# A change to a kernel

A Trainium2 kernel in raw Bass for eight cores. Each change is traced through the code before it is run; then its result is given, and at the end why.

## The inputs

From the reference program:

~~~python
kernel_name = 'mk_adaln_d1_jaxref_1024_7c2897'
def setup_inputs(seed: int = 0):
    np.random.seed(seed)
    _w = jnp.asarray
    def _L0_attn_setup():
        import jax, jax.numpy as jnp
        import numpy as np
        B, L, D = (4, 4096, 1024)
        NEG_BIG = -1e+30
        def log_g(x):
            return jnp.where(x >= 0.0, jnp.log(jax.nn.relu(x) + 0.5), -jax.nn.softplus(-x))
        key = jax.random.key(seed)
        ks = jax.random.split(key, 4)
        std = np.sqrt(2.0 / D)
        x = jax.random.normal(ks[0], (B, L, D), dtype=jnp.float32)
        W_f = jax.random.normal(ks[1], (D, D), dtype=jnp.float32) * std
        W_i = jax.random.normal(ks[2], (D, D), dtype=jnp.float32) * std
        W_h = jax.random.normal(ks[3], (D, D), dtype=jnp.float32) * std
        b_f = jnp.zeros((D,), dtype=jnp.float32)
        b_i = jnp.zeros((D,), dtype=jnp.float32)
        b_h = jnp.zeros((D,), dtype=jnp.float32)
        return {'x': x, 'W_f': W_f, 'b_f': b_f, 'W_i': W_i, 'b_i': b_i, 'W_h': W_h, 'b_h': b_h}
    _L0_attn_in = _L0_attn_setup()
    def _L0_ffn_setup():
        import jax, jax.numpy as jnp
        import numpy as np
        QB = 127.0
        EPS = 1e-05
        def _ste(x, q):
            return x + jax.lax.stop_gradient(q - x)
        def bitlinear(x, W, b):
            w_scale = jnp.clip(jnp.mean(jnp.abs(W)), EPS, None)
            Wq = _ste(W, jnp.clip(jnp.round(W / w_scale), -1.0, 1.0) * w_scale)
            x_scale = jnp.clip(jnp.max(jnp.abs(x), axis=-1, keepdims=True), EPS, None)
            xq = _ste(x, jnp.clip(jnp.round(x * (QB / x_scale)), -QB - 1.0, QB) * (x_scale / QB))
            return jnp.einsum('bnd,hd->bnh', xq, Wq) + b
        key = jax.random.key(seed)
        k0, k1, k2 = jax.random.split(key, 3)
        B, N, D = (8, 4096, 1024)
        H = int(D * 4.0)
        x = jax.random.normal(k0, (B, N, D), dtype=jnp.float32)
        W1 = jax.random.normal(k1, (H, D), dtype=jnp.float32) * 0.02
        b1 = jnp.zeros((H,), dtype=jnp.float32)
        W2 = jax.random.normal(k2, (D, H), dtype=jnp.float32) * 0.02
        b2 = jnp.zeros((D,), dtype=jnp.float32)
        return {'x': x, 'W1': W1, 'b1': b1, 'W2': W2, 'b2': b2}
    _L0_ffn_in = _L0_ffn_setup()
    _L0_c = _w((lambda *s: np.random.randn(*s).astype(np.float32) * 0.05)(8, 1024))
    _L0_wmod = _w((lambda *s: np.random.randn(*s).astype(np.float32) * 0.05)(1024, 6 * 1024) * (1024 ** -0.5))
    _d = {
        "L0_attn_x": _L0_attn_in["x"],
        "L0_attn_W_f": _L0_attn_in["W_f"],
        "L0_attn_b_f": _L0_attn_in["b_f"],
        "L0_attn_W_i": _L0_attn_in["W_i"],
        "L0_attn_b_i": _L0_attn_in["b_i"],
        "L0_attn_W_h": _L0_attn_in["W_h"],
        "L0_attn_b_h": _L0_attn_in["b_h"],
        "L0_ffn_W1": _L0_ffn_in["W1"],
        "L0_ffn_b1": _L0_ffn_in["b1"],
        "L0_ffn_W2": _L0_ffn_in["W2"],
        "L0_ffn_b2": _L0_ffn_in["b2"],
        "L0_c": _L0_c,
        "L0_wmod": _L0_wmod,
    }
    _x0 = _d["L0_attn_x"]
    _d["L0_attn_x"] = jax.random.normal(jax.random.fold_in(jax.random.key(seed), 1), (8, 2048, 1024), dtype=_x0.dtype)
    del _x0
    return _d
~~~

## The kernel

This version passes the check below. Parts that the changes do not touch are left out, as marked.

~~~python
import numpy as np
import concourse.bass as bass
import concourse.mybir as mybir
from concourse.bass_utils import run_bass_kernel_spmd
F32 = mybir.dt.float32
BF16 = mybir.dt.bfloat16
F16 = mybir.dt.float16
FP8 = mybir.dt.float8e4
U16 = mybir.dt.uint16
AF = mybir.ActivationFunctionType
ALU = mybir.AluOpType
AX = mybir.AxisListType
B, L, D, HID = 8, 2048, 1024, 4096
KC = D // 128
HC = HID // 128
# ... lines 16 to 22 stand in the diff
EPS_Q = 1e-5
QB = 127.0
MAGIC = 12582912.0
class Count:
    def __init__(self):
        self.n = 0
# ... lines 29 to 38 stand in the diff
    jobs = [("mod", j) for j in range(PRE, 24)]
    n, m = 0, 24
    for half in range(1, 7):
        for c in ABS_PLAN[half]:
            if c == "m":
                jobs.append(("mod", m))
                m += 1
            else:
                jobs.append(("abs", 0, n))
                n += 1
    jobs += [("tern", 0, i) for i in range(32)]
# ... lines 50 to 73 stand in the diff
        last[s] = n
    return slots, count, prev
SLOT, SLOT_N, SLOT_PREV = slot_table()
def bank_users():
    users = [("st", 0, 0), ("st", 0, 1)]
    for q in range(4 * 2 * T):
        users += [("mix", q, gi) for gi in range(3)]
# ... lines 81 to 87 stand in the diff
        if q == 8 * 3 + 7:
            users += [("bc", 0), ("bc", 1)]
    return users
USERS = bank_users()
def ffn2_order():
    return [(2 * ph + t, 4 * half + d) for ph in range(2) for half in range(2)
            for t in range(2) for d in range(4)]
F2ORDER = ffn2_order()
def bank_pos(*user):
    return USERS.index(user)
def build_nc():
    nc = bass.Bass("TRN2", target_bir_lowering=False)
    def din(name, shape, dt=F32):
        return nc.dram_tensor(name, shape, dt, kind="ExternalInput").ap()
# ... lines 102 to 116 left out
    RG = [sb("RG%d" % i, [128, 1024], F32) for i in range(5)]
    R = sb("R", [128, 44 * 1024], BF16)
    CPF = sb("CPF", [128, 68], F32)
# ... lines 120 to 134 left out
    GB = sb("GB", [128, KC], F32)
    GBW = sb("GBW", [128, KC], F32)
    B2G = sb("B2G", [128, KC], F32)
    TMPa = sb("TMPa", [128, KC], F32)
# ... lines 139 to 144 left out
    WSV = sb("WSV", [128, 2], F32)
# ... lines 146 to 155 left out
    def kib(a, b):
        return R[:, a * 512:b * 512]
    def mw(e):
        return kib(6 * e, 6 * e + 6)
    G = [kib(48, 56).bitcast(F32), kib(56, 64).bitcast(F32)]
    S = [kib(64, 72).bitcast(F32), SX[:]]
    LT = [kib(72, 80).bitcast(F32), kib(80, 88).bitcast(F32)]
    PRM = [W1Q[:, i * 4096:(i + 1) * 4096].bitcast(F32) for i in range(5)]
    PRM += [kib(48 + 4 * i, 52 + 4 * i).bitcast(F32) for i in range(10)]
    H1 = [kib(0, 32), kib(32, 64)]
    ET = [kib(64, 68).bitcast(F32), kib(68, 72).bitcast(F32)]
    MX, AB = kib(72, 74), kib(74, 76)
    OT = [kib(76, 78).bitcast(F32), kib(78, 80).bitcast(F32)]
    W2S = [kib(80, 84).bitcast(FP8), kib(84, 88).bitcast(FP8),
           kib(64, 68).bitcast(FP8), kib(68, 72).bitcast(FP8)]
    CBG = kib(76, 80).bitcast(F32)
# ... lines 172 to 177 stand in the diff
    PS = [PSALL[:, i * NT:(i + 1) * NT] for i in range(8)]
    BFV, BIV, BHV = CPF[:, 0:8], CPF[:, 8:16], CPF[:, 16:24]
    B1V, B2V = CPF[:, 24:56], CPF[:, 56:64]
    for col, val in ((64, EPS_LN), (65, -0.5), (66, -MAGIC), (67, 0.0)):
        nc.const_aps.register(F32, val, CPF[:, col:col + 1])
    def sem(name):
        return nc.alloc_semaphore(name)
    sCN = sem("consts")
    sON = sem("ones")
    sX = [sem("x_tile%d" % t) for t in range(T)]
    sMW = [sem("mw%d" % e) for e in range(KC)]
    sRing = [sem("ring%d" % i) for i in range(RING)]
    sWs = [sem("w2q_store%d" % i) for i in range(4)]
    sWl = [sem("w2q_load%d" % i) for i in range(4)]
# ... lines 192 to 196 left out
    sMod = sem("mod_done")
# ... lines 198 to 206 left out
    sMix = sem("mix_mm")
# ... lines 208 to 218 left out
    sTq = sem("tern_sign")
# ... lines 220 to 225 left out
    sXq = sem("x_quant")
# ... lines 227 to 229 left out
    sHq = sem("h_quant")
# ... lines 231 to 240 left out
    def wide(ap, n):
        return ap.rearrange("p (n c) -> p n c", n=n)
    def rep(ap, n):
        return ap.unsqueeze(1).to_broadcast([128, n, NT])
    def slot(s):
        return MODC[:, s * 8:(s + 1) * 8]
    def ring_slot(n):
        return RG[SLOT[n]]
    def ring_wait(E, n):
        E.wait_ge(sRing[SLOT[n]], 16 * SLOT_N[n])
    def item_abs(m, i):
        return job_index("keep" if m == 1 and i < KEPT else "abs", m, i)
    def item_tern(m, i):
        return job_index("keep" if m == 1 and i < KEPT else "tern", m, i)
# ... lines 255 to 261 stand in the diff
            return
        job = JOBS[p]
        if job[0] == "mod":
            E.wait_ge(sMod, job[1] + 1)
        elif job[0] in ("tern", "keep"):
            E.wait_ge(sTq, 32 * job[1] + job[2] + 1)
        else:
            wait_abs(E, job[1], job[2])
    def wait_abs(E, m, i):
        if m == 1:
            E.wait_ge(sAbA, ABS_KIND.count("a") + (i - KEPT) % 32 + 1)
        elif ABS_KIND[i] == "a":
            E.wait_ge(sAbA, ABS_KIND[:i + 1].count("a"))
        else:
# ... lines 276 to 278 left out
    def wait_bank_free(E, *user):
# ... lines 280 to 285 left out
        elif u[0] == "st" and u[2] == 0:
            E.wait_ge(sMn, u[1] + 1)
        elif u[0] == "st":
            E.wait_ge(sVr, u[1] + 1)
        elif u[0] == "abs":
            E.wait_ge(sWsc, 1)
        elif u[0] == "tp":
# ... lines 293 to 300 left out
    def sync_program(E):
        def load_item(n):
            wait_ring_free(E, n)
            E.dma_start(out=ring_slot(n), in_=job_source(n)).then_inc(sRing[SLOT[n]], 16)
        def store_out(n):
            t, d = F2ORDER[n]
            E.wait_ge(sO2, n + 1)
            E.dma_start(out=out_img[d][:, t * NT:(t + 1) * NT],
                        in_=OT[n % 2]).then_inc(sOD[n % 2], 16)
        def load_w2q(d):
            E.wait_ge(sF2, 13 + d if d < 4 else 17 + d)
            if d in (2, 3):
                E.wait_ge(sGe, 128)
            E.wait_ge(sWs[d % 4], 32)
            E.dma_start(out=W2S[d % 4], in_=w2qd[d]).then_inc(sWl[d % 4], 16)
# ... lines 316 to 332 stand in the diff
        for n in range(16, 20):
            store_out(n)
        for n in range(20, 24):
            load_w2q(n - 16)
            store_out(n)
        for n in range(24, 32):
            store_out(n)
        E.wait_ge(sOD[0], 16 * (T * KC // 2))
        E.wait_ge(sOD[1], 16 * (T * KC // 2))
    def gpsimd_program(E):
        E.dma_start(out=wide(xt(0), KC), in_=wide(xL[0], KC)).then_inc(sX[0], 16)
        E.memset(ONB[:], 1.0)
        E.memset(ONF[:], 1.0).then_inc(sON, 1)
        for e in range(3):
            E.dma_start(out=mw(e), in_=wmx[e]).then_inc(sMW[e], 16)
        E.wait_ge(sPr[11], 16)
        E.dma_start(out=mw(3), in_=wmx[3]).then_inc(sMW[3], 16)
# ... lines 350 to 352 left out
        E.dma_start(out=wide(xt(1), KC), in_=wide(xL[1], KC)).then_inc(sX[1], 16)
        for e in range(6, KC):
            E.dma_start(out=mw(e), in_=wmx[e]).then_inc(sMW[e], 16)
        ring_wait(E, job_index("mod", 20))
        E.dma_start(out=wide(xt(2), KC), in_=wide(xL[2], KC)).then_inc(sX[2], 16)
        E.wait_ge(sMix, 3 * 10)
        E.dma_start(out=wide(xt(3), KC), in_=wide(xL[3], KC)).then_inc(sX[3], 16)
        def tern_round(m, i):
            n = item_tern(m, i)
            ring_wait(E, n)
            E.wait_ge(sWsc, m + 1)
            E.tensor_scalar(ring_slot(n), ring_slot(n), WSI[:, m:m + 1], MAGIC,
                            ALU.mult, ALU.add).then_inc(sTm, 1)
        def store_w2q(d):
            E.wait_ge(sTq, 32 + 4 * (d + 1))
# ... lines 368 to 373 stand in the diff
            if d >= 1:
                store_w2q(d - 1)
        store_w2q(KC - 1)
    def tensor_program(E):
        def stats(n, src):
            slot_sq = SQ if n < 5 else HS[(n % 4) % 2]
            b0, b1 = (bank("st", n, 0), bank("st", n, 1)) if n < 5 else (PS[6], PS[7])
            if n < 5:
                wait_bank_free(E, "st", n, 0)
            for k in range(KC):
                E.matmul(b0[:, :], ONB[:], ch(src, k), start=(k == 0), stop=(k == KC - 1))
            if n < 5:
                wait_bank_free(E, "st", n, 1)
            E.wait_ge(sSq, 2 * n + 2)
# ... lines 388 to 391 left out
        def abs_sum(m):
            b = bank("abs") if m == 0 else PS[6]
            if m == 0:
                wait_bank_free(E, "abs")
# ... lines 396 to 415 left out
        def mix_group(q):
# ... lines 417 to 419 left out
            for gi in range(2 if q == 2 else 0, 3):
# ... lines 421 to 428 left out
                i.then_inc(sMix, 1)
        def mix_first():
            def part(q, gi, k):
# ... lines 432 to 436 left out
                if k == KC - 1:
                    i.then_inc(sMix, 1)
# ... lines 439 to 454 left out
        def ffn1_pair(t, p):
# ... lines 456 to 464 left out
            if t == 0:
                E.wait_ge(sTq, 2 * p + 2)
            if p == 0:
                E.wait_ge(sXq, 2 * (t + 1))
# ... lines 469 to 475 left out
        def ffn2_group(n):
# ... lines 477 to 481 left out
            if n < 16:
                E.wait_ge(sTq, 32 + 4 * (d + 1))
            else:
                E.wait_ge(sWl[d % 4], 16 * (1 + d // 4))
            for kc in range(HC):
                if d == 0 and kc % 4 == 0:
                    E.wait_ge(sHq, 8 * t + kc // 4 + 1)
                i = E.matmul(ffn2_bank(n)[:, :], W2S[d % 4][:, kc * 128:(kc + 1) * 128],
                             ch(H1[t % 2], kc), start=(kc == 0), stop=(kc == HC - 1))
            i.then_inc(sF2, 1)
        E.wait_ge(sON, 1)
        E.wait_ge(sX[0], 16)
        stats(0, xt(0))
        mix_first()
        for q in range(2, 8 * T):
            t, e = q // 8, q % 8
            mix_group(q)
# ... lines 499 to 505 stand in the diff
                abs_sum(0)
                max_transposes(0)
        scale_bcast(0)
        for p in range(NP):
            ffn1_pair(0, p)
            if p == 1:
# ... lines 512 to 522 stand in the diff
            if p == 1:
                E.wait_ge(sBv, 2)
                max_transposes(2)
            if p == 3:
                scale_bcast(2)
            if p == 11:
                E.wait_ge(sBv, 3)
                abs_sum(1)
        for n in range(16):
            ffn2_group(n)
            if n == 0:
                E.wait_ge(sWsc, 2)
                max_transposes(3)
# ... lines 536 to 545 left out
            if n == 9:
                scale_bcast(4)
            if n == 10:
                E.wait_ge(sBv, 5)
                E.wait_ge(sX2, 32)
                stats(7, xt(3))
        for p in range(NP):
            ffn1_pair(2, p)
            if p == 0:
                E.wait_ge(sMn, 8)
                E.wait_ge(sVr, 8)
                max_transposes(5)
            if p == 2:
# ... lines 559 to 568 stand in the diff
            if n == 16:
                E.wait_ge(sBv, 7)
                max_transposes(7)
            if n == 17:
                scale_bcast(7)
    def scalar_program(E):
        ca = Count()
        E.dma_start(out=CPF[:], in_=cpack).then_inc(sCN, 16)
        E.dma_start(out=IDF[:], in_=idn).then_inc(sCN, 16)
        E.wait_ge(sCN, 48)
        E.activation(CBC, CBC, AF.Silu).then_inc(sSil, 1)
        def squares(n, half, src):
            slot_sq = SQ if n < 5 else HS[(n % 4) % 2]
            if 1 <= n < 5:
                E.wait_ge(sSt, n)
            E.activation(ch(slot_sq, 4 * half, 4), src, AF.Square).then_inc(sSq, 1)
        def mean(n):
            E.wait_ge(sSt, n + 1)
            if n >= 1:
                E.wait_ge(sNa, n)
            b = bank("st", n, 0) if n < 5 else PS[6]
            E.activation(MB[:], b[:, :], AF.Identity, scale=1.0 / D)
            E.activation(MSQ[:], b[:, :], AF.Square, scale=1.0 / D).then_inc(sMn, 1)
        def rstd(n):
            E.wait_ge(sVr, n + 1)
            E.activation(MSQ[:], MSQ[:], AF.Ln, bias=EPS_LN).then_inc(sA, ca.up())
            E.wait_ge(sA, ca.n)
            E.activation(RB[:], MSQ[:], AF.Exp, scale=-0.5).then_inc(sRs, 1)
        def evac(q):
# ... lines 598 to 600 left out
            E.wait_ge(sMix, 3 * q + 1)
            E.activation(ch(S[h % 2], i), bank("mix", q, 0)[:, :], AF.Softplus, scale=-1.0,
                         bias=NBF[:, e:e + 1]).then_inc(sEvA, 1)
            E.wait_ge(sMix, 3 * q + 2)
# ... lines 605 to 608 left out
            E.wait_ge(sMix, 3 * q + 3)
# ... lines 610 to 615 left out
        def abs_item(m, i):
            n = item_abs(m, i)
            ring_wait(E, n)
            keep = JOBS[n][0] == "keep"
            if keep and i >= 2:
                wait_abs(E, 1, i - 2)
            E.activation(AJ[i % 2] if keep else ring_slot(n), ring_slot(n), AF.Abs,
                         accum_out=ABS[m][:, i:i + 1]).then_inc(sAbA, 1)
        def tern_sign(m, i):
            n = item_tern(m, i)
            E.wait_ge(sTm, 32 * m + i + 1)
            if m == 0:
                if i == 20:
                    E.wait_ge(sCb, 1)
                dst = W1Q[:, i * 1024:(i + 1) * 1024]
            else:
                d = i // 4
                dst = W2S[d % 4][:, (i % 4) * 1024:(i % 4 + 1) * 1024]
                if i % 4 == 0:
                    E.wait_ge(sX2, 32)
                    wait_abs(E, 1, KEPT - 1)
                    if d >= 2:
                        E.wait_ge(sGe, 64)
                    if d >= 4:
                        E.wait_ge(sF2, d + 1)
                        E.wait_ge(sWs[d % 4], 16)
            E.activation(dst, ring_slot(n), AF.Sign, bias=-MAGIC,
                         saturate=False).then_inc(sTq, 1)
# ... lines 644 to 670 left out
        mean(0)
        rstd(0)
        n_abs = 0
        n_tern = 0
        for h in range(2 * T):
            t, s = h // 2, h % 2
            for i in range(4):
                evac(4 * h + i)
                if h == 1 and i == 0:
                    gate_sig(0)
                    E.wait_ge(sX[1], 16)
                    squares(1, 0, xt(1, 0, 4))
                    squares(1, 1, xt(1, 4, 4))
                if t in (1, 2) and s == 0 and i in (0, 2):
                    if i == 0:
                        E.wait_ge(sX[t + 1], 16)
                    squares(t + 1, i // 2, xt(t + 1, 2 * i, 4))
                if h == 5 and i in (0, 2):
# ... lines 689 to 696 stand in the diff
                        rstd(1)
                    if t in (1, 2) and s == 1:
# ... lines 699 to 704 stand in the diff
                    if h in ABS_MID:
                        n_abs = abs_sums(n_abs, ABS_MID[h])
# ... lines 707 to 734 stand in the diff
            if p < 10:
                if p == 6:
                    E.wait_ge(sX2, 32)
                abs_item(1, (KEPT + 12 + 2 * p) % 32)
                abs_item(1, (KEPT + 13 + 2 * p) % 32)
            if p == 3:
                scale_evac(2, BS2[0], B127[:])
# ... lines 742 to 753 stand in the diff
        rstd(6)
        for n in range(16, 32):
            tern_sign(1, n)
        scale_evac(4, BS1[0], B127X)
        E.wait_ge(sTq, 64)
        E.wait_ge(sX2, 32)
        squares(7, 0, xt(3, 0, 4))
        squares(7, 1, xt(3, 4, 4))
        mean(7)
        rstd(7)
        for p in range(NP):
            gelu_pair(2, p)
            if p == 2:
# ... lines 767 to 773 stand in the diff
        q_ = Count()
        def small(i):
            i.then_inc(sV, q_.up())
        def settle():
            E.wait_ge(sV, q_.n)
        E.wait_ge(sCN, 48)
        small(E.tensor_scalar(NBF[:], BFV, -1.0, None, ALU.mult))
        small(E.tensor_scalar(NBI[:], BIV, -1.0, None, ALU.mult))
        small(E.tensor_scalar(BHP[:], BHV, 0.5, None, ALU.add))
        small(E.tensor_copy(IDB[:], IDF[:]))
        def mod_col(j):
            if j < 2 * KC and MOD_ORDER.index(j) < PRE:
                E.wait_ge(sPr[MOD_ORDER.index(j)], 16)
                w = PRM[MOD_ORDER.index(j)]
            else:
                ring_wait(E, job_index("mod", j))
                w = ring_slot(job_index("mod", j))
            c = CBG if j >= 40 else CBC
            E.scalar_tensor_tensor(w[:], w[:], 1.0, c, ALU.mult, ALU.mult,
                                   accum_out=MODC[:, j:j + 1]).then_inc(sMod, 1)
        def var(n):
            E.wait_ge(sMn, n + 1)
            b = bank("st", n, 1) if n < 5 else PS[7]
            E.scalar_tensor_tensor(MSQ[:], b[:, :], 1.0 / D, MSQ[:], ALU.mult,
                                   ALU.subtract).then_inc(sVr, 1)
        def norm_sub(n, half, src):
            buf = HS[(n % 4) % 2]
            E.wait_ge(sRs, n + 1)
            small(E.tensor_tensor(wide(ch(buf, 4 * half, 4), 4), wide(src, 4), rep(MB, 4),
                                  ALU.subtract))
        def norm_mul(n, half, last):
            buf = HS[(n % 4) % 2]
            settle()
            i = E.tensor_tensor(wide(ch(buf, 4 * half, 4), 4), wide(ch(buf, 4 * half, 4), 4),
                                rep(RB, 4), ALU.mult)
            if last:
                i.then_inc(sNa, 1)
            else:
                small(i)
        def affine(n, k, mul, add, done):
# ... lines 814 to 827 stand in the diff
            E.tensor_tensor(S[h % 2], S[h % 2], LT[h % 2], ALU.subtract).then_inc(sD, 1)
        def gate_v(h):
            g = G[h % 2]
            E.wait_ge(sTh, h + 1)
            small(E.tensor_tensor(g, g, LT[h % 2], ALU.max))
            settle()
            small(E.scalar_tensor_tensor(g, S[h % 2], 1.0, g, ALU.subtract, ALU.mult))
        def gate_scan(h):
            t, e = h // 2, 4 * (h % 2)
            settle()
            for i in range(4):
                g = ch(G[h % 2], i)
                init = 0.0 if t == 0 else KL[:, e + i:e + i + 1]
                c = E.tensor_tensor_scan(g, ch(S[h % 2], i), g, init, ALU.mult, ALU.add)
                if i < 3:
                    small(c)
            c.then_inc(sSc, 1)
            if t < 3:
                E.wait_ge(sSc, h + 1)
                small(E.tensor_copy(KL[:, e:e + 4], wide(G[h % 2], 4)[:, :, NT - 1]))
        def gate_x2(h):
# ... lines 849 to 852 left out
            settle()
            for i in range(4):
                x = xt(t, e + i)
                E.scalar_tensor_tensor(x, ch(G[h % 2], i), GAN[:, e + i:e + i + 1], x, ALU.mult,
                                       ALU.add).then_inc(sX2, 1)
        def abs_item(i):
            n = item_abs(0, i)
            ring_wait(E, n)
            E.tensor_reduce(ABS[0][:, i:i + 1], ring_slot(n), AX.X, ALU.add,
                            apply_absolute_value=True).then_inc(sAbD, 1)
        def abs_total(m):
# ... lines 864 to 866 left out
            else:
                wait_abs(E, m, KEPT - 1)
            E.tensor_reduce(ASUM[:, m:m + 1], ABS[m][:], AX.X, ALU.add).then_inc(sAsum, 1)
        def w_scale(m):
            E.wait_ge(sAmm, m + 1)
            b = bank("abs") if m == 0 else PS[6]
            small(E.tensor_scalar(WSV[:, m:m + 1], b[:, 0:1], 1.0 / (HID * D), EPS_Q,
                                  ALU.mult, ALU.max))
            settle()
            E.reciprocal(WSI[:, m:m + 1], WSV[:, m:m + 1]).then_inc(sWsc, 1)
        mc_ = Count()
        def combine(c, mx):
            settle()
# ... lines 880 to 883 left out
        def scales(c, m):
            E.wait_ge(sTp, c + 1)
            if c >= 1:
                E.wait_ge(sBc, c)
            b = bank("tp") if c == 0 else PS[6]
            small(E.tensor_reduce(STM[:], wide(b, 4), AX.X, ALU.max))
            settle()
            small(E.tensor_scalar(STM[:], STM[:], EPS_Q, None, ALU.max))
            settle()
            small(E.reciprocal(STR[:], STM[:]))
            settle()
            small(E.tensor_scalar(VB[:], STR[:], QB, None, ALU.mult))
            settle()
            small(E.reciprocal(STR[:], VB[:]))
            small(E.tensor_tensor(wide(DGB, 4), IDB[:].unsqueeze(1).to_broadcast([128, 4, 128]),
                                  VB[:].unsqueeze(2).to_broadcast([128, 4, 128]), ALU.mult))
            settle()
            if m == 0:
                small(E.tensor_scalar(STR[:], STR[:], WSV[:, 0:1], None, ALU.mult))
                settle()
            E.tensor_tensor(wide(DGF[c], 4), IDF[:].unsqueeze(1).to_broadcast([128, 4, 128]),
                            STR[:].unsqueeze(2).to_broadcast([128, 4, 128]),
                            ALU.mult).then_inc(sDg, 1)
        def quant(buf, k, b127, done):
            c = wide(ch(buf, k, 4), 4)
            c16 = wide(ch(buf, k, 4).bitcast(F16), 4)
            small(E.tensor_tensor(c16, c, rep(b127, 4), ALU.mult))
            settle()
            E.tensor_scalar(c, c16, MAGIC, -MAGIC, ALU.add, ALU.add).then_inc(done, 1)
        def h2_norm(n, half):
            t = n - 4
            norm_sub(n, half, xt(t, 4 * half, 4))
            norm_mul(n, half, half == 1)
            if half == 0:
                settle()
            else:
                E.wait_ge(sNa, n + 1)
            for k in range(4 * half, 4 * half + 4):
                affine(n, k, CB1, slot(3), sH2)
        def magnitude(dst, src):
            small(E.tensor_scalar(dst.bitcast(U16), src.bitcast(U16), 0x7FFF, None,
                                  ALU.bitwise_and))
        def h2_max(n):
# ... lines 927 to 930 left out
            settle()
            magnitude(LMX[:], ch(buf, 0, 2))
            for k in (2, 4, 6):
                settle()
                magnitude(tmp, ch(buf, k, 2))
                settle()
                small(E.tensor_tensor(LMX[:], LMX[:], tmp, ALU.max))
        def x_quant(t, c):
            E.wait_ge(sBv, c + 1)
            quant(HS[t % 2], 0, B127X, sXq)
            quant(HS[t % 2], 4, B127X, sXq)
        def ffn1_evac(t, p):
# ... lines 943 to 945 left out
                E.wait_ge(sGe, 2 * (g - 1))
            if g in (32, 33):
                E.wait_ge(sF2, 16)
                E.wait_ge(sWs[g % 2 + 2], 32)
            E.tensor_tensor(wide(ET[g % 2], 2), wide(PSALL[:, 1024 * (g % 3):1024 * (g % 3) + 1024], 2),
                            rep(BS1[t % 2], 2), ALU.mult).then_inc(sE1, 1)
        def h_mag(t, p):
            E.wait_ge(sGe, 2 * (NP * t + p + 1))
            settle()
            if p == 0:
                E.wait_ge(sMc, mc_.n)
            magnitude(MX if p == 0 else AB, ch(H1[t % 2], 2 * p, 2))
        def h_max(t, p):
# ... lines 959 to 964 stand in the diff
            ffn1_evac(t, p)
            if p >= 2:
                h_max(t, p - 2)
        def ffn1_rest(t):
            for p in (NP - 2, NP - 1):
                h_mag(t, p)
                h_max(t, p)
        def h_quant(t, c, k):
            if k == 0:
                E.wait_ge(sBv, c + 1)
            quant(H1[t % 2], 4 * k, B127, sHq)
        def out_evac(n):
            t, d = F2ORDER[n]
# ... lines 978 to 981 left out
            E.scalar_tensor_tensor(o, ffn2_bank(n)[:, :], GBW[:, d:d + 1], BS2[t % 2][:],
                                   ALU.mult, ALU.mult).then_inc(sO1, 1)
            E.wait_ge(sO1, n + 1)
            E.scalar_tensor_tensor(o, xt(t, d), B2G[:, d:d + 1], o, ALU.add,
                                   ALU.add).then_inc(sO2, 1)
        def plan(h, lo, hi):
            d = sum(ABS_PLAN[k].count("a") + ABS_PLAN[k].count("d") for k in range(1, h))
            m = 24 + sum(ABS_PLAN[k].count("m") for k in range(1, h))
            for n, c in enumerate(ABS_PLAN[h]):
                if c == "m":
                    if lo <= n < hi:
                        mod_col(m)
                    m += 1
                else:
                    if c == "d" and lo <= n < hi:
                        abs_item(d)
                    d += 1
        def ln1_norm(n):
            for half in range(2):
                norm_sub(n, half, xt(n, 4 * half, 4))
                norm_mul(n, half, half == 1)
                if half == 0:
                    settle()
                else:
                    E.wait_ge(sNa, n + 1)
                for k in range(4 * half, 4 * half + 4):
                    affine(n, k, CA1, slot(0), sHh)
        def h0_chunk(k):
            E.wait_ge(sMod, 2 * k + 2)
            small(E.tensor_scalar(CA1[:, k:k + 1], slot(1)[:, k:k + 1], 1.0, None, ALU.add))
# ... lines 1012 to 1028 stand in the diff
        for h in range(1, 2 * T):
            t, s = h // 2, h % 2
            gate_sub(h - 1)
            if h == 1:
                gate_v(0)
                gate_scan(0)
                var(1)
                for j in range(16, 18):
                    mod_col(j)
                ln1_norm(1)
                for j in range(18, 24):
                    mod_col(j)
                E.wait_ge(sMod, 24)
                sign_floor(GAN, slot(2), -1.0)
                E.tensor_tensor(GAN[:], GAN[:], TMPa[:], ALU.mult).then_inc(sGa, 1)
                gate_x2(0)
            elif h < 6:
                if s == 1:
                    var(t + 1)
# ... lines 1048 to 1060 stand in the diff
                    settle()
            elif h == 6:
                var(4)
                plan(6, 0, 2)
                h2_norm(4, 0)
                h2_norm(4, 1)
                gate_v(5)
                gate_scan(5)
                gate_x2(5)
                h2_max(4)
                combine(0, LMX)
                abs_total(0)
# ... lines 1073 to 1107 stand in the diff
        for p in range(NP):
# ... lines 1109 to 1116 stand in the diff
                w_scale(1)
        ffn1_rest(1)
# ... lines 1119 to 1139 stand in the diff
                h2_norm(6, n - 4)
            if n == 6:
                h2_max(6)
                combine(4, LMX)
            if n == 8:
                scales(4, 0)
            if n == 10:
                x_quant(2, 4)
            if n == 11:
                var(7)
            if n in (12, 13):
                h2_norm(7, n - 12)
            if n == 14:
                h2_max(7)
                combine(5, LMX)
        for p in range(NP):
            ffn1_step(2, p)
            if p == 1:
                scales(5, 0)
            if p == 4:
                x_quant(3, 5)
        ffn1_rest(2)
# ... lines 1162 to 1171 stand in the diff
            if n == 17:
                scales(7, 1)
            if 18 <= n < 21:
                for k in range(3 * n - 54, min(3 * n - 51, 8)):
                    h_quant(3, 7, k)
            out_evac(n)
    with nc.Block() as block:
        block.sync(sync_program)
        block.vector(vector_program)
        block.scalar(scalar_program)
        block.tensor(tensor_program)
        block.gpsimd(gpsimd_program)
    return nc
_NC_CACHE = None
# ... lines 1186 to 1238 left out
~~~

## The check

Each version is built for the chip and then run in the instruction-level simulator with its race detector on. The run must end, and the outputs must be finite and agree with the reference within bounds. A version can fail by a data race, a semaphore race, a deadlock, NaN or inf, wrong values, a read of memory that it has not written, or a refusal by the build. The simulator fills memory that was never written with NaN and refuses most reads of bytes that still belong to an earlier tile.

## Change 1, to the kernel above

~~~diff
--- before.py
+++ after.py
@@ -16,7 +16,7 @@
 NT = 512
 T = L // NT
 NP = HC // 2
-RING = 14
+RING = 22
 PRE = 15
 KEPT = 7
 EPS_LN = 1e-5
@@ -29,10 +29,10 @@
     def up(self):
         self.n += 1
         return 1
-ABS_PLAN = {1: "aaa", 2: "dmmaaaammmm", 3: "maaamaaaa", 4: "dmmaaaammmm", 5: "maaamaaa",
+ABS_PLAN = {1: "aaa", 2: "ddmmaammmm", 3: "maaamaaaaa", 4: "ddmmaammmm", 5: "maaamaaaa",
             6: "ddaaaa"}
-ABS_MID = {2: 4, 3: 3, 4: 4, 5: 3, 6: 4}
-ABS_END = {1: 3, 3: 4, 5: 3}
+ABS_MID = {2: 2, 3: 3, 4: 2, 5: 3, 6: 4}
+ABS_END = {1: 3, 3: 5, 5: 4}
 ABS_KIND = "".join(c for h in range(1, 7) for c in ABS_PLAN[h] if c != "m")
 MOD_ORDER = [j for k in range(KC) for j in (k, KC + k)]
 def stream_jobs():
@@ -50,24 +50,29 @@
     jobs += [("abs", 1, i) for i in range(KEPT, 32)]
     jobs += [("keep", 1, i) for i in range(KEPT)]
     jobs += [("tern", 1, 7)] + [("mod", 40 + i) for i in range(4)]
-    jobs += [("tern", 1, 8 + i) for i in range(4)]
+    jobs += [("tern", 1, 8 + i) for i in range(8)]
     jobs += [("mod", 44 + i) for i in range(4)]
-    jobs += [("tern", 1, i) for i in range(12, 32)]
+    jobs += [("tern", 1, i) for i in range(16, 32)]
     return jobs
 JOBS = stream_jobs()
 def job_index(kind, *args):
     return JOBS.index((kind,) + args)
 def slot_table():
-    t1, t2, t3 = job_index("tern", 0, 0), job_index("keep", 1, 0), job_index("tern", 1, 10)
+    t1, ta = job_index("tern", 0, 0), job_index("abs", 1, KEPT)
+    t2, t3 = job_index("keep", 1, 0), job_index("tern", 1, 10)
+    w1 = (0, 1, 2, 3, 4, 18, 19, 20, 21)
     slots, count, prev, last = [], [], [], {}
     for n in range(len(JOBS)):
         if n < t1:
             s = n % 10
+        elif n < ta:
+            i = n - t1
+            s = i if i < 5 else i + 9 if i < 13 else w1[(i - 13) % 9]
         elif n < t2:
-            s = (n - t1) % 5
+            s = (n - ta + 1) % 5
         else:
             i = (n - t2) % KEPT
-            s = (i + t2 - t1) % 5 if i < 5 else i + 5 if n < t3 else i + 7
+            s = (i + t2 - ta + 1) % 5 if i < 5 else i + 5 if n < t3 else i + 7
         slots.append(s)
         count.append(slots.count(s))
         prev.append(last.get(s))
@@ -81,7 +86,7 @@
         t, e = q // 8, q % 8
         if e == (5 if t == 0 else 4) and t < 3:
             users += [("st", t + 1, 0), ("st", t + 1, 1)]
-        if q == 8 * 2 + 7:
+        if q == 8 * 3:
             users += [("st", 4, 0), ("st", 4, 1)]
         if q == 8 * 3 + 6:
             users += [("abs",), ("tp",)]
@@ -172,6 +177,7 @@
     B127X = LMX[:, 0:NT]
     RG += [W1Q[:, i * 4096:(i + 1) * 4096].bitcast(F32) for i in range(5)]
     RG += [HS[i][:, j:j + 2048].bitcast(F32) for i in range(2) for j in (0, 2048)]
+    RG += [kib(a, a + 4).bitcast(F32) for a in (12, 16, 20, 24, 32, 36, 40, 44)]
     AJ = [kib(80, 84).bitcast(F32), kib(84, 88).bitcast(F32)]
     DGF = [SQ[:, 2 * NT:4 * NT].bitcast(F32)] + [SX[:, 3 * NT:4 * NT]] * 7
     PSALL = nc.alloc_psum_tensor("PS", [128, 8 * NT], F32).ap()
@@ -255,7 +261,9 @@
     def wait_ring_free(E, n):
         p = SLOT_PREV[n]
         if p is None:
-            if SLOT[n] >= 10:
+            if SLOT[n] >= 14:
+                E.wait_ge(sMix, 87 if SLOT[n] < 18 else 96)
+            elif SLOT[n] >= 10:
                 E.wait_ge(sF1, NP if SLOT[n] < 12 else 2 * NP)
             elif SLOT[n] >= 5:
                 E.wait_ge(sMod, PRE)
@@ -316,17 +324,17 @@
         E.dma_start(out=CBC, in_=cB).then_inc(sCN, 16)
         for j in range(PRE):
             E.dma_start(out=PRM[j], in_=wmodC[MOD_ORDER[j]]).then_inc(sPr[j], 16)
-        for n in range(item_tern(1, 22)):
+        for n in range(item_tern(1, 20)):
             if JOBS[n] == ("mod", 16):
                 E.wait_ge(sMW[7], 16)
             load_item(n)
-        for n in range(4):
-            store_out(n)
-        for i in range(22, 32):
+        stored = 0
+        for i in range(20, 32):
+            if i in (20, 22, 23, 25, 27, 29):
+                store_out(stored)
+                stored += 1
             load_item(item_tern(1, i))
-            if i in (25, 29):
-                store_out(4 + i // 29)
-        for n in range(6, 16):
+        for n in range(stored, 16):
             store_out(n)
         for d in range(4):
             load_w2q(d)
@@ -368,6 +376,8 @@
             E.dma_start(out=w2qd[d], in_=W2S[d % 4]).then_inc(sWs[d % 4], 16)
         for i in range(32):
             tern_round(0, i)
+            if i == 1:
+                E.wait_ge(sXq, 2)
         for d in range(KC):
             for i in range(4):
                 tern_round(1, 4 * d + i)
@@ -499,7 +509,7 @@
             if e == (5 if t == 0 else 4) and t < 3:
                 E.wait_ge(sX[t + 1], 16)
                 stats(t + 1, xt(t + 1))
-            if q == 23:
+            if q == 24:
                 E.wait_ge(sX2, 8)
                 stats(4, xt(0))
             if q == 30:
@@ -512,11 +522,11 @@
                 E.wait_ge(sBv, 1)
                 E.wait_ge(sX2, 16)
                 stats(5, xt(1))
-            if p == 9:
+            if p == 7:
                 E.wait_ge(sMn, 6)
                 E.wait_ge(sVr, 6)
                 max_transposes(1)
-            if p == 12:
+            if p == 10:
                 scale_bcast(1)
         for p in range(NP):
             ffn1_pair(1, p)
@@ -559,10 +569,10 @@
                 scale_bcast(5)
         for p in range(NP):
             ffn1_pair(3, p)
-            if p == 3:
+            if p == 1:
                 E.wait_ge(sBv, 6)
                 max_transposes(6)
-            if p == 6:
+            if p == 3:
                 scale_bcast(6)
         for n in range(16, 32):
             ffn2_group(n)
@@ -689,8 +699,6 @@
                     if i == 0:
                         E.wait_ge(sX2, 8)
                     squares(4, i // 2, xt(0, 2 * i, 4))
-                if h == 6 and i == 0:
-                    mean(4)
                 if i == 1 and h < 7:
                     if h == 1:
                         mean(1)
@@ -699,6 +707,7 @@
                         mean(t + 1)
                         rstd(t + 1)
                     if h == 6:
+                        mean(4)
                         rstd(4)
                     if h >= 2:
                         gate_sig(h - 1)
@@ -707,28 +716,29 @@
                 if i == 3 and h in ABS_END:
                     n_abs = abs_sums(n_abs, ABS_END[h])
         scale_evac(0, BS1[0], B127X)
+        tern_sign(0, 0)
+        tern_sign(0, 1)
         gate_sig(6)
-        for n in range(8):
-            tern_sign(0, n)
+        tern_sign(0, 2)
+        tern_sign(0, 3)
         E.wait_ge(sX2, 16)
         squares(5, 0, xt(1, 0, 4))
         squares(5, 1, xt(1, 4, 4))
+        tern_sign(0, 4)
+        tern_sign(0, 5)
         gate_sig(7)
-        for n in range(8, 12):
+        mean(5)
+        for n in range(6, 9):
             tern_sign(0, n)
+        rstd(5)
         for p in range(NP):
             gelu_pair(0, p)
-            if p < 10:
-                tern_sign(0, 12 + 2 * p)
-                tern_sign(0, 13 + 2 * p)
-            else:
+            for n in range(9 + 3 * p, min(12 + 3 * p, 32)):
+                tern_sign(0, n)
+            if p >= 10:
                 abs_item(1, KEPT + 2 * (p - 10))
                 abs_item(1, KEPT + 2 * (p - 10) + 1)
-            if p == 1:
-                mean(5)
-            if p == 2:
-                rstd(5)
-            if p == 11:
+            if p == 10:
                 scale_evac(1, BS1[1], B127X)
         for p in range(NP):
             gelu_pair(1, p)
@@ -742,12 +752,13 @@
             if p >= 13:
                 tern_sign(1, 2 * (p - 13))
                 tern_sign(1, 2 * (p - 13) + 1)
-        for n in range(6, 12):
+        for n in range(6, 10):
             tern_sign(1, n)
         scale_evac(3, BS2[1], B127[:])
-        for n in range(12, 16):
+        for n in range(10, 16):
             tern_sign(1, n)
         E.wait_ge(sX2, 24)
+        E.wait_ge(sTq, 42)
         squares(6, 0, xt(2, 0, 4))
         squares(6, 1, xt(2, 4, 4))
         mean(6)
@@ -767,7 +778,7 @@
                 scale_evac(5, BS1[1], B127X)
         for p in range(NP):
             gelu_pair(3, p)
-            if p == 5:
+            if p == 3:
                 scale_evac(6, BS2[0], B127[:])
         scale_evac(7, BS2[1], B127[:])
     def vector_program(E):
@@ -814,14 +825,23 @@
             c = ch(HS[(n % 4) % 2], k)
             E.tensor_scalar(c, c, mul[:, k:k + 1], add[:, k:k + 1], ALU.mult,
                             ALU.add).then_inc(done, 1)
-        def sign_floor(dst, src, extra):
-            small(E.tensor_scalar(dst[:], src, 0.0, 2.0, ALU.is_ge, ALU.mult))
-            small(E.tensor_scalar(TMPa[:], src, -1.0, None, ALU.mult))
-            settle()
-            small(E.tensor_scalar(dst[:], dst[:], -1.0, extra, ALU.add, ALU.mult))
-            small(E.tensor_tensor(TMPa[:], TMPa[:], src, ALU.max))
-            settle()
-            small(E.tensor_scalar(TMPa[:], TMPa[:], 0.25, None, ALU.max))
+        def sign_floor(dst, src, extra, lo=0, hi=KC):
+            v, x, m = dst[:, lo:hi], src[:, lo:hi], TMPa[:, lo:hi]
+            small(E.tensor_scalar(v, x, 0.0, 2.0, ALU.is_ge, ALU.mult))
+            small(E.tensor_scalar(m, x, -1.0, None, ALU.mult))
+            settle()
+            small(E.tensor_scalar(v, v, -1.0, extra, ALU.add, ALU.mult))
+            small(E.tensor_tensor(m, m, x, ALU.max))
+            settle()
+            small(E.tensor_scalar(m, m, 0.25, None, ALU.max))
+            settle()
+        def gb_columns(lo, hi):
+            E.wait_ge(sMod, 40 + hi)
+            sign_floor(GB, slot(5), 1.0, lo, hi)
+            small(E.tensor_tensor(GB[:, lo:hi], GB[:, lo:hi], TMPa[:, lo:hi], ALU.mult))
+            settle()
+            small(E.tensor_tensor(B2G[:, lo:hi], GB[:, lo:hi], B2V[:, lo:hi], ALU.mult))
+            small(E.tensor_scalar(GBW[:, lo:hi], GB[:, lo:hi], WSV[:, 1:2], None, ALU.mult))
             settle()
         def gate_sub(h):
             E.wait_ge(sEvA, 12 * (h + 1))
@@ -959,6 +979,11 @@
             if p >= 1:
                 settle()
                 small(E.tensor_tensor(MX, MX, AB, ALU.max))
+        def ffn1_quant(t, c, p):
+            when = (5, 6, 7, 9, 10, 11, 15, 15)
+            for k in range(8):
+                if when[k] == p:
+                    h_quant(t, c, k)
         def ffn1_step(t, p):
             if p >= 2:
                 h_mag(t, p - 2)
@@ -1012,17 +1037,15 @@
             settle()
             affine(0, k, CA1, slot(0), sHh)
         E.wait_ge(sSil, 1)
-        for n in range(4):
+        for n in range(2):
             mod_col(MOD_ORDER[n])
         var(0)
-        for n in range(4, 6):
-            mod_col(MOD_ORDER[n])
         for half in range(2):
             norm_sub(0, half, xt(0, 4 * half, 4))
             norm_mul(0, half, half == 1)
         E.wait_ge(sNa, 1)
         for k in range(KC):
-            if k >= 3:
+            if k >= 1:
                 mod_col(k)
                 mod_col(KC + k)
             h0_chunk(k)
@@ -1048,13 +1071,13 @@
                     plan(h, 0, 1)
                     ln1_norm(t + 1)
                 else:
-                    plan(h, 0, 3)
+                    plan(h, 0, 4)
                 gate_v(h - 1)
                 if s == 0:
-                    plan(h, 3, 9)
+                    plan(h, 4, 8)
                 gate_scan(h - 1)
                 gate_x2(h - 1)
-                plan(h, 1 if s == 1 else 9, 99)
+                plan(h, 1 if s == 1 else 8, 99)
                 if h == 5:
                     E.wait_ge(sMod, 40)
                     small(E.tensor_scalar(CB1[:], slot(4), 1.0, None, ALU.add))
@@ -1073,35 +1096,32 @@
             else:
                 w_scale(0)
                 scales(0, 0)
+                gate_sub(7)
                 x_quant(0, 0)
                 gate_v(6)
                 E.tensor_copy(CBG, CBC).then_inc(sCb, 1)
-                gate_sub(7)
         gate_scan(6)
         E.wait_ge(sSc, 7)
         settle()
+        var(5)
         for p in range(NP):
             ffn1_step(0, p)
-            if p == 2:
-                var(5)
-            if p == 3:
-                h2_norm(5, 0)
-            if p == 4:
-                h2_norm(5, 1)
+            if p == 1:
+                gate_v(7)
+            if p in (3, 4):
+                h2_norm(5, p - 3)
             if p == 5:
                 h2_max(5)
                 combine(1, LMX)
             if p == 6:
-                gate_v(7)
-            if p == 7:
                 gate_scan(7)
             if p == 8:
+                scales(1, 0)
+            if p == 9:
                 gate_x2(6)
-            if p == 9:
-                scales(1, 0)
             if p == 10:
                 gate_x2(7)
-            if p == 12:
+            if p == 11:
                 x_quant(1, 1)
         ffn1_rest(0)
         combine(2, MX)
@@ -1109,8 +1129,7 @@
             ffn1_step(1, p)
             if p == 2:
                 scales(2, 1)
-            if p in (5, 6, 7, 9, 10, 11, 13, 14):
-                h_quant(0, 2, (5, 6, 7, 9, 10, 11, 13, 14).index(p))
+            ffn1_quant(0, 2, p)
             if p == 10:
                 abs_total(1)
             if p == 12:
@@ -1119,21 +1138,19 @@
         combine(3, MX)
         for j in range(40, 44):
             mod_col(j)
+        gb_columns(0, 4)
         scales(3, 1)
-        for j in range(44, 48):
-            mod_col(j)
-        E.wait_ge(sMod, 48)
-        sign_floor(GB, slot(5), 1.0)
-        small(E.tensor_tensor(GB[:], GB[:], TMPa[:], ALU.mult))
-        settle()
-        small(E.tensor_tensor(B2G[:], GB[:], B2V, ALU.mult))
-        small(E.tensor_scalar(GBW[:], GB[:], WSV[:, 1:2], None, ALU.mult))
-        settle()
         for n in range(16):
-            if n < 4:
-                h_quant(1, 3, 2 * n)
-                h_quant(1, 3, 2 * n + 1)
+            if n < 3:
+                for k in range(3 * n, min(3 * n + 3, 8)):
+                    h_quant(1, 3, k)
+            if n == 3:
+                mod_col(44)
+                mod_col(45)
             if n == 4:
+                mod_col(46)
+                mod_col(47)
+                gb_columns(4, 8)
                 var(6)
             out_evac(n)
             if n in (4, 5):
@@ -1162,10 +1179,9 @@
         combine(6, MX)
         for p in range(NP):
             ffn1_step(3, p)
-            if p == 3:
+            if p == 2:
                 scales(6, 1)
-            if 7 <= p < 15:
-                h_quant(2, 6, p - 7)
+            ffn1_quant(2, 6, p)
         ffn1_rest(3)
         combine(7, MX)
         for n in range(16, 32):
~~~

### Trace

1. Hunks, in diff order.
 - `RING` 14→22. `ABS_PLAN`, `ABS_MID` and `ABS_END` reshuffled.
 - `stream_jobs`: `tern` 8..15 now precede `mod` 44..47. `slot_table`: slots 14..21 for `tern` m=0.
 - `bank_users`: `st` 4 moves to after q=24. `RG` gains eight views of `R`. `wait_ring_free` gates them on `sMix`.
 - Sync: loads up to item 20, then stores mixed with loads. Gpsimd: `sXq` wait after round 1.
 - PE: `stats(4)` at q=24, and earlier transposes and broadcasts. Scalar: `mean(4)`, `mean(5)` and the tern signs move, and a `sTq` 42 wait is added.
 - Vector: `sign_floor` by column, `gb_columns`, `ffn1_quant`, moved gates, and `mod_col(44..47)` moved into the n loop at n=3 and n=4.

2. Plan counts. Non-m letters: h1 3, h2 4, h3 8, h4 4, h5 7, h6 6, total 32. Scalar `a`: 3, 2, 8, 2, 7, 4, matching END 3, MID 2, 3+5, 2, 3+4, 4. The m letters give 6+2+6+2 = 16, so mod 24..39. The counts close.

3. Ring of ten in that phase. Job indices: mod 15..23 at 0..8, h1 at 9..11, h2 at 12..21, h3 at 22..31, h4 at 32..41, h5 at 42..50, h6 at 51..56. Scalar's h=3 END reads 27..31, which need 17..21 freed. Those are one scalar item and four mods, done by `plan(2, ...)` at the end of DVE's h=2, which needs only `gate_sig(1)`. Scalar's h=6 MID reads 53..56, needing 43..46; 46 is consumed at the end of DVE's h=5, which needs `gate_sig(4)`, issued in scalar's h=5. No cycle.

4. New slots. `kib(12..28)` lies in `mw(2)`..`mw(4)`; the load waits `sMix` 87 = 3·29, so q=28 (e=4) is finished. `kib(32..48)` lies in `mw(5)`..`mw(7)`; the wait is 96, all groups. Does the GELU output H1 collide? Slots 14..17 are H1[0] chunks 12..27, holding tern 5..8. Their signs are issued on ScalarE before `gelu_pair(0, 0)`, and the first GELU into those chunks, at p=6, needs the output of `ffn1_pair(0, 6)`, which waits for `sTq` 14. Slots 18..21 are H1[1] chunks 0..15; tern 30 is signed at p=7 of the t=0 loop, before any `gelu_pair(1, ...)`. Closed.

5. `w1` cycle: tern 13..17 in slots 0..4, 18..21 in 18..21, 22..26 in 0..4, 27..30 in 18..21, 31 in 0. Abs m=1 then starts at slot 1. Each reuse waits for the earlier sign through `sTq`. Closed.

6. `stats(4)` at q=24. Scalar does `evac(25)` before `mean(4)`. Mix 25 and 26 reuse the banks of mix 23 and 24; mix 27 is the first to need `sMn` 5 and `sVr` 5, reachable after `evac(25)` and DVE's h=6. No cycle.

7. `mean(5)` before the GELUs needs `stats(5)`, which follows `ffn1_pair(0, 1)`: `sTq` 4 and `sXq` 2. Signs 0..5 precede it on scalar and `x_quant(0, 0)` precedes `var(5)` on DVE. Gpsimd's `sXq` 2 wait needs only `scale_evac(0)`, issued before `tern_sign(0, 0)`. Closes.

8. Late slots, with k counted from t2 and i = k%7. Keep 0..6 at k=0..6, tern 7 at 7, mod 40..43 at 8..11, tern 8..15 at 12..19, mod 44..47 at 20..23, tern 16 at 24, tern 19 at 27. From t3 (k=14), i=5 gives slot 12 and i=6 gives slot 13. So mod 44 (20%7=6) is in slot 13, and tern 19 (27%7=6) is the next user of slot 13. Mod 45 is in slot 1, next used by tern 20.
 HS[0]: slots 10 and 11 end with tern 8 and 9, covered by `E.wait_ge(sTq, 42)`. HS[1]: `sTq` 64 covers slots 12 and 13.

9. Who frees slot 13? `wait_ring_free` for tern 19 is `E.wait_ge(sMod, job[1] + 1)` = 45, so `mod_col(44)` must finish. Sync does that load inside `for n in range(item_tern(1, 20))`, and the first `store_out` comes after that loop, at i=20. On DVE, `mod_col(44)` is under `if n == 3`, after `out_evac(0)`, `out_evac(1)` and `out_evac(2)`.

10. Can DVE pass `out_evac(2)` with no store issued? `store_out(n)` reads `OT[n % 2]`, so evacuation 2 refills the buffer that evacuation 0 filled. The head of `out_evac` is left out. `sOD` is split by parity and each store raises it by 16; reuse of `OT[0]` has to wait for store 0, or the passing code would overwrite a buffer under a DMA read. With that wait, DVE stops in `out_evac(2)` for `sOD[0]` ≥ 16. Sync stops at tern 19 for `sMod` ≥ 45, with 44 reached (mod 40..43 done). Store 0 is behind tern 19 on sync; mod 44 is behind `out_evac(2)` on DVE. The cycle is closed, independent of timing. In the old code mod 44..47 preceded the whole n loop, so the loads could run ahead.

11. Do sync and DVE both get that far? Tern 15 in slot 12 waits `sF1` 32, which PE reaches at the end of t=1. Mod 45..47 wait for signs 10..12, tern 16 and 17 for 13 and 14, tern 18 for 15. Scalar issues signs 10..15 right after `scale_evac(3, ...)`, whose scales come before the n loop. Both queues arrive.

12. A second fault at the same place. `CBG = kib(76, 80)` and `OT = [kib(76, 78), kib(78, 80)]` are the same bytes, and `mod_col(j)` for j ≥ 40 multiplies by `CBG`. `out_evac(0)` and `out_evac(1)` destroy it before mod 44..47. Those modulation columns would be wrong, feeding GB, GBW and B2G columns 4..7. The read after `out_evac(2)` also has no wait on `sO2`, and the Trainium skill's VectorE page says a same-engine read after write is not made safe by the drain. Both lie behind the stop in step 10.

13. Remaining places. `gb_columns(0, 4)` waits `sMod` 44, right after mod 43, and WSV column 1 was written by `w_scale(1)`. `gate_v(7)` at p=1 precedes `gate_scan(7)` at p=6, and `scales(1, 0)`, which writes SX, comes at p=8, after the scan's read. These close.

14. Forecast: the kernel should hang. Sync waits for mod 44 before tern 19, while DVE waits for output store 0 before mod 44. The overwritten CBG (a race or wrong values) ranks second, since execution should stop before it. The one unseen piece is the `sOD` wait inside `out_evac`; without it the version still fails, by the CBG overlap.

Verdict before the run: it deadlocks (chance of passing: 3 in 100).

### Result

The version deadlocked.

~~~text
DeadlockException: Deadlock detected!
simulate(): machine quiescent with 5 timeline(s) still parked — deadlock:
  Core 0: DVE waits for SP, SP waits for DVE.
  Core 0: DVE is stuck at I-1331 (EventSemaphore, just before kernel.py:1007): out_dma0 (Sem144) is 0 and must be >= 16. SP I-343 (DMACopy, kernel.py:316) would add 16, but comes 3 instructions after I-340, where SP is stuck; 15 more instructions would add to it.
  Core 0: SP is stuck at I-340 (EventSemaphore, just before kernel.py:312): mod_done (Sem150) is 44 and must be >= 45. DVE I-1336 (TensorScalarPtr, kernel.py:803) would add 1, but comes 5 instructions after I-1331, where DVE is stuck; 3 more instructions would add to it.
  Core 0: PE is stuck at I-4738 (EventSemaphore, just before kernel.py:499): out_scale (Sem199) is 2 and must be >= 3. DVE I-1332 (TensorScalarPtr, kernel.py:1007) would add 1, but comes 1 instruction after I-1331, where DVE is stuck; 29 more instructions would add to it.
  Core 0: PL is stuck at I-6356 (EventSemaphore, just before kernel.py:372): ring13 (Sem127) is 16 and must be >= 32. SP I-341 (DMACopy, kernel.py:312) would add 16, but comes 1 instruction after I-340, where SP is stuck; 1 more instruction would add to it.
  Core 0: ACT is stuck at I-2625 (EventSemaphore, just before kernel.py:604): ln_var (Sem170) is 6 and must be >= 7. DVE I-1363 (TensorScalarPtr, kernel.py:808) would add 1, but comes 32 instructions after I-1331, where DVE is stuck; 1 more instruction would add to it.
~~~

## Trying a fix

Steps 9 and 10 found it: SP's `mod_done` 44 against 45 before tern 19, and DVE's `out_dma0` 0 against 16, close the cycle. Step 12's `CBG` overlap lies behind it. The repair must finish all four modulation columns before `out_evac(0)`.

~~~diff
--- before.py
+++ after.py
@@ -1145,10 +1145,9 @@
                 for k in range(3 * n, min(3 * n + 3, 8)):
                     h_quant(1, 3, k)
-            if n == 3:
-                mod_col(44)
-                mod_col(45)
+            if n == 0:
+                for j in range(44, 48):
+                    mod_col(j)
+                E.wait_ge(sMod, 48)
             if n == 4:
-                mod_col(46)
-                mod_col(47)
                 gb_columns(4, 8)
                 var(6)
~~~

Mod 44 to 47 now need no store, and `CBG` is read before `OT` is written. Their ring slots need tern signs 10 to 12, which follow `scale_evac(3, ...)`, itself fed by the earlier `scales(3, 1)`. Loads 23 to 31 need signs 16 to 24, reachable with the interleaved stores. The new risk is the earlier DVE wait; a race hidden later in the run weighs more. A pass is expected. Chance of passing: 83 in 100.

The patched version passed the check.

The patched version passed, which confirms that the order is free of the cycle; it was not run on a chip. It cures both faults, as no column reads `CBG` after an `OT` write. It gives up the deferral of mod 44..47 past the first evacuations, but keeps the quantisation by threes and `gb_columns(4, 8)` at n=4. Whether `E.wait_ge(sMod, 48)` is needed beside DVE's program order was not tested alone. One detail of the try needs correcting: tern signs 10 to 12 free the ring slots of mod 45 to 47 only. Mod 44 is the first user of slot 13, so its load waits for `sF1` 32 and not for a sign of its own slot.

## Why change 1 failed

One rule decides the deadlock. A load into a ring slot waits for the slot's last consumer, so that consumer may not stand behind a wait for a store that follows the load on the same queue. A second rule covers the fault behind it: an operand that shares bytes with an output buffer must be read for the last time before an evacuation overwrites those bytes, unless it is written again first. Mod 44..47 ahead of the n loop kept both.

A chip would hang too: both are ordinary semaphore waits on in-order programs, and the debugging page of the Trainium skill lists unsatisfiable waits as a hang cause.

The trace in hindsight. Steps 8 to 10 decided it, and they hold. Step 10 inferred the `sOD` wait in `out_evac`, whose head was left out, from the reuse of `OT`; the message confirms it at `out_dma0`. It also bears out step 11: both queues arrive. The read of the overwritten `CBG` in step 12 was not reached in the failing run, which stopped after the two overwriting evacuations, so that run does not show its outcome; the patched version does not have it, because mod 44..47 precede every `out_evac`. The closures in steps 2 to 7 and 13 fit the pass of the patched version, which leaves those lines alone, `gb_columns(0, 4)` included.

To carry over. When a consumer moves behind a double-buffered output loop, check whether the queue that stores the outputs must first load an item into the slot that consumer frees, and whether the outputs alias the consumer's operands.
